# Gated attention over tokens and context, then routed expert feed-forward

A Trainium2 kernel in raw Bass, and a series of changes to it. Each change is traced through the code, then its result is given.

The kernel normalises `x` and `ctx_in`, projects them with weights split into high and low halves, and runs attention over 8 units (2 batches by 4 groups of 4 heads). A prologue on each compute engine fills the first tiles, then each compute engine walks the same software-pipelined `slot(n)` sequence, in which TensorE scores and multiplies, ScalarE takes exponentials, VectorE takes maxima and normalises, and Pool computes low halves and powers. The PSUM banks `o_ps`, `tv`, `pj` and `st_ps` are reused for many purposes. A routed expert stage then runs through its own slots, with `o_ps[i % 2]` holding each product. All order between engines comes from counted semaphores such as `exp_ok`, `norm_ok` and `ysd_ok`, with `wait_ge` ahead of each reuse.

## The kernel

This version passes the check below. Parts that the changes do not touch are left out, as marked.

~~~python
from contextlib import ExitStack
import concourse.bass as bass
from concourse import mybir
P = 128
F32 = mybir.dt.float32
F32R = mybir.dt.float32r
F16 = mybir.dt.float16
BF16 = mybir.dt.bfloat16
U8 = mybir.dt.uint8
ALU = mybir.AluOpType
ACT = mybir.ActivationFunctionType
AX_X = mybir.AxisListType.X
LN_EPS = 1e-5
RMS_EPS = 1e-8
V_SCALE = 32.0
MASKED = 1e30
def flamingo_gated_block(nc, x, ctx_in, mask, g_xattn, g_ffn, ln_x_g, ln_x_b, ln_l_g, ln_l_b, qn_g, kn_g,
                         Wq, Wkv, Wout, bout, router, w_gate, w_up, w_down, out):
    B, N, D = x.shape
    C = ctx_in.shape[1]
    DH = qn_g.shape[0]
    INNER = Wq.shape[1]
    H = INNER // DH
    HG = 4
    NG = H // HG
    GC = HG * DH
    QT = N // P
    T = B * QT
    UNITS = B * NG
    SLOTS = 8 * UNITS
    E, _, F = w_gate.shape
    FC = F // P
    W3 = 3 * GC
    BC = B * C
    VW = 2 * DH + 1
    M_ROWS = DH + HG
    with ExitStack() as ctx:
        def sb(name, shape, dt):
            return ctx.enter_context(nc.sbuf_tensor(name, shape, dt))
        def ps(name, shape, dt):
            return ctx.enter_context(nc.psum_tensor(name, shape, dt))
        def sem(name):
            return ctx.enter_context(nc.semaphore(name))
# ... lines 44 to 79 left out
        LNW = B * N + P
# ... lines 81 to 86 left out
        HL = [sb(f"hl{k}", [P, 2, 4, N], F16) for k in range(2)]
# ... lines 88 to 90 left out
        V = [v[:, :].rearrange("p (t h c) -> p t h c", t=QT, c=VW) for v in v_flat]
# ... lines 92 to 103 left out
        NP = 4
# ... lines 105 to 129 left out
        NH = 3
# ... lines 131 to 165 left out
        rt_step, rt_exp_in, rt_exp, w_ok = sem("rt_step"), sem("rt_exp_in"), sem("rt_exp"), sem("w_ok")
        wsp_hi, wsp_lo, g_mm, u_mm, th_ok, gt_ok, hid_ok, hlo_ok, d_mm, y_ok = (sem(n) for n in (
            "wsp_hi", "wsp_lo", "g_mm", "u_mm", "th_ok", "gt_ok", "hid_ok", "hlo_ok", "d_mm", "y_ok"))
        out_ok = sem("out_ok")
        pcst_ok = [sem(f"pcst_ok{h}") for h in range(HG)]
        kc2_z, kc2_ok, cm_ok = sem("kc2_z"), sem("kc2_ok"), sem("cm_ok")
        def need(eng, s, count):
            if count > 0:
                eng.wait_ge(s, count)
        FIRST, LAST = -4, SLOTS + 4
        def batch(u):
            return u // NG
        def group(u):
            return u % NG
# ... lines 180 to 182 left out
        W_AT = {(FIRST, -1)[u] if u < 2 else 8 * u - 8: u for u in range(UNITS)}
        W_LO_AT = {2 if u == 1 else n: u for n, u in W_AT.items()}
# ... lines 185 to 187 left out
        cst_at = {8 * u: u for u in range(UNITS)}
        def s_pair(n):
            j = n + (10 if n < 5 else 11)
            return j if 8 <= j < SLOTS else None
        S_MORE = {4: 15}
        AHEAD = (0, 1)
# ... lines 194 to 199 left out
        def need_tv(eng, n):
            need(eng, cklo_ok, 1)
            need(eng, lo_ok, QT + len([m for m in t_at if m < n]))
            need(eng, vlo_ok, len([m for m in v_at if m < n]))
        W_PARTS = ([(0, 0, 2 * GC)] + [(g, GC, GC) for g in range(1, NG)] + [(1, 0, GC)]
                   + [(g, 2 * GC, GC) for g in range(NG)] + [(g, 0, GC) for g in range(2, NG)])
        W_ALL = len(W_PARTS)
        def is_slot(n):
            return 0 <= n < SLOTS
        def head_done(n):
            m = n - 3
            return m // 2 if is_slot(m) and m % 2 == 1 and n - 1 == m + 2 else None
        def qk_bank(tau):
            k = tau if tau < QT else tau % 2
            return big[:, 512 * k:512 * (k + 1)] if tau < 2 * QT else pj[:, :]
        def turn_bank(tau):
            return (o_ps[tau % 2] if tau < 2 * QT else tv)[:, :]
        def first_v_bank(t):
            return o_ps[t % 2][:, :]
        def ctx_banks():
            return tv, pj
        def o_part(G, q):
            return o_ps[G % 2][:, (DH + 1) * q:(DH + 1) * (q + 1)]
        OUT_AT = {49 + 2 * t: t for t in range(QT)}
        NORM_AT = 59
        BIAS_AT = {19: 0, 27: 1}
        O_ORDER = list(range(2 * QT)) + [2 * QT + 2 * t + h for h in range(2) for t in range(QT)]
        TURN_AT = {49 + i: i for i in range(3 * QT)}
        ROUTE_AT = {64: (0,), 65: (1, 2)}
        HALF = INNER // 2
# ... lines 230 to 237 left out
        PART = 512
        PARTS = [(k, c) for k in (0, 2, 1) for c in range(E * F // PART)]
        SPLIT_AT = {49 + i: i for i in range(len(PARTS))}
# ... lines 241 to 246 left out
        CHAIN_ROWS = [P, BC, P, P, P, P]
        CHAIN_COLS = [QT, 1, QT, QT, QT, QT]
        XSLOTS = E * B * FC
# ... lines 250 to 253 left out
        TURN_X = {2 + t: 3 * QT + t for t in range(QT)}
        RES_X = {4 + t: QT + t for t in range(QT)}
        Z_X, ROWS_X, LOGIT_X = 8, 9, 11
        ROUTE_X0, ROUTE_X1 = {0: (3, 4), 1: (5,), 2: (6,), 3: (7,)}, {11 + k: (k,) for k in range(8)}
        def routed(b, k):
            return rt_ps[:, k + 1] if b and k not in (4, 8, 14) else rt[b][:, k]
        def routed_v(b, k):
            if b and k in (1, 5, 6):
                return rt_ps[:, 5].rearrange("p t e -> p (t e)")[:, k * QT:(k + 1) * QT]
            return rs[b][:, k, :]
        BY_ACT = (0, 4, 6)
        def weighted_by_dve(e):
            return e not in BY_ACT
        def weighted(e):
            return len([k for k in range(e + 1) if weighted_by_dve(k) == weighted_by_dve(e)])
# ... lines 269 to 368 left out
        def _(pool):
# ... lines 370 to 383 left out
            def weights_lo(i):
                g, first, width = W_PARTS[i]
                pool.wait_ge(whi_ok, g + 1)
                cols = slice(g * W3 + first, g * W3 + first + width)
                nc.gpsimd.tensor_tensor(wqkv_lo[:, cols], wqkv[:, cols], wqkv_hi[:, cols], ALU.subtract).then_inc(wlo_ok, 1)
            def inverse_rms(tau):
                pool.wait_ge(ss_ok, tau + 1)
                need(pool, norm_ok, tau - QT + 1)
                nc.gpsimd.tensor_tensor(rms_r[:, tau % QT, :], meansq[:, tau % QT, :], power[:, 0:8],
                                        ALU.pow).then_inc(rr_ok, 1)
            one = ident[0:HG, 0:HG]
            def one_hot(k):
                pool.wait_ge(ident_h_ok, 1)
                pool.wait_ge(const_z, 3)
                if k:
                    pool.wait_ge(wlo_ok, NG + 3)
                nc.gpsimd.tensor_copy(W2[k][DH:M_ROWS, 0:2, :, :].rearrange("p a e n -> p (a e) n"),
                                      one.unsqueeze(2).broadcast_to([HG, HG, N])).then_inc(onehot_ok, 1)
                if not k:
                    pool.wait_ge(onehot_ok, 1)
                    nc.gpsimd.tensor_copy(K2c[DH:M_ROWS, :, :, :].rearrange("p (g a) e c -> p g (a e) c", g=NG),
                                          one.unsqueeze(1).unsqueeze(3).broadcast_to([HG, NG, HG, BC])).then_inc(onehot_ok, 1)
                pool.wait_ge(onehot_ok, k + 2)
            one_hot(0)
            rsqrt(CH_B0A)
            rsqrt(CH_CTX)
            rsqrt(CH_B0B)
            nc.gpsimd.memset(kc2[:, :, :, :, :], 0.0).then_inc(kc2_z, 1)
            pool.wait_ge(z_ok, 1 + QT)
            weights_lo(0)
            nc.gpsimd.memset(Vst[:, :, :, :], 0.0).then_inc(const_z, 1)
            pool.wait_ge(lnlo_ok, 2)
            for i in range(1, NG):
                weights_lo(i)
            inverse_rms(0)
            inverse_rms(1)
            weights_lo(NG)
# ... lines 421 to 423 left out
            for k in range(2):
                last = nc.gpsimd.memset(V[k][:, :, :, DH:DH + 1], V_SCALE)
            last.then_inc(const_z, 1)
            def copied_lo(t):
                toks = slice(t * P, (t + 1) * P)
                pool.wait_ge(f32_ok, t + 1)
                nc.gpsimd.tensor_tensor(HL[1][:, 1, :, toks], copies[t % 2].rearrange("p (c n) -> p c n", c=4),
                                        HL[1][:, 0, :, toks], ALU.subtract).then_inc(lop_ok, 1)
            def value_lo(t):
                pool.wait_ge(vf32_ok, t + 1)
                nc.gpsimd.tensor_tensor(V[0][:, t, :, DH + 1:VW], copies[2 + t % 2].rearrange("p (h d) -> p h d", d=DH),
                                        V[0][:, t, :, 0:DH], ALU.subtract).then_inc(vlop_ok, 1)
            inverse_rms(4)
            inverse_rms(5)
# ... lines 438 to 440 left out
            pool.wait_ge(cms_ok, 1)
            nc.gpsimd.tensor_tensor(kc_r[:, :], kc_ms[:, :], power[0:BC, :], ALU.pow).then_inc(crr_ok, 1)
            copied_lo(0)
            inverse_rms(6)
            copied_lo(1)
            inverse_rms(7)
            value_lo(0)
            value_lo(1)
            for i in range(NG + 3, W_ALL - 1):
                weights_lo(i)
            value_lo(2)
            copied_lo(2)
            pool.wait_ge(ln1v_ok, 1)
            nc.gpsimd.tensor_tensor(ln_t[:, CH_B1B, 2, :], ln_v[:, CH_B1B, :], power[:, 0:QT], ALU.pow).then_inc(ln1p_ok, 1)
            weights_lo(W_ALL - 1)
            inverse_rms(2 * QT)
            copied_lo(3)
            value_lo(3)
            def link(ins):
                pool_step[0] += 1
                ins.then_inc(ln1_step, 1)
                pool.wait_ge(ln1_step, pool_step[0])
            pool_step = [0]
            def second_scale(b):
                c = CH_2A + b
                rsqrt(c)
                pool.wait_ge(lnr_ok, c + 1)
                link(nc.gpsimd.tensor_tensor(ln_t[:, c, 0, :], moments[:, b * QT:(b + 1) * QT, 0], ln_r[:, c, :], ALU.mult))
                nc.gpsimd.tensor_scalar(ln_t[:, c, 1, :], ln_t[:, c, 0, :], -1.0, None, ALU.mult).then_inc(z2b_ok, 1)
            def slot(n):
                if n - 1 in qk_at and n - 1 > FIRST and n != 1:
                    inverse_rms(qk_at[n - 1])
                m = n - 1
                if is_slot(m):
                    pool.wait_ge(exp_ok, m + 1)
                    need(pool, pv_ok, m + 1 - NP)
                    nc.gpsimd.tensor_tensor(p_lo[m % NP][:, :], p[m % NP][:, :], p_hi[m % NP],
                                            ALU.subtract).then_inc(plo_ok, 1)
                if n == 1:
                    inverse_rms(qk_at[0])
                if n - 1 in cst_at:
                    u = n // 8
                    pool.wait_ge(cexp_ok, u + 1)
                    for h in range(HG):
                        need(pool, pcst_ok[h], 48 * u)
                    nc.gpsimd.tensor_tensor(pc_lo[:, :], pc[:, :], pc_hi[:, :], ALU.subtract).then_inc(cplo_ok, 1)
                if n == LN1_AT + 5:
                    pool.wait_ge(ln1hi_ok, 1)
                    cols = slice(N, B * N)
                    nc.gpsimd.tensor_tensor(lnT_lo[:, cols], lnT[:, cols], lnT_hi[:, cols],
                                            ALU.subtract).then_inc(ln1lo_ok, 1)
                if n in BIAS_AT:
                    b = BIAS_AT[n]
                    pool.wait_ge(gb_ok, 1)
                    pool.wait_ge(z1_ok, QT)
                    tok = slice(b * QT, (b + 1) * QT)
                    nc.gpsimd.tensor_tensor(x_sb[:, tok, :], x_sb[:, tok, :],
                                            bout_b[:, :].unsqueeze(1).broadcast_to([P, QT, D]), ALU.add).then_inc(xb_ok, 1)
                if n == NORM_AT:
                    second_scale(0)
            for n in range(FIRST, LAST):
                slot(n)
            def expert_slot(n):
                m = n - 1
                if is_xslot(m):
                    pool.wait_ge(hid_ok, m + 1)
                    need(pool, d_mm, m + 1 - NH)
                    nc.gpsimd.tensor_tensor(hid_lo[m % NH], hid[m % NH], hid_hi[m % NH], ALU.subtract).then_inc(hlo_ok, 1)
                if n == Z_X - 1:
                    second_scale(1)
                m = n - 4
                if is_xslot(m) and m % FC == FC - 1 and expert_of(m)[1] == 0:
                    e = expert_of(m)[0]
                    pool.wait_ge(ysd_ok if weighted_by_dve(e) else ysa_ok, weighted(e))
                    if e == 0:
                        pool.wait_ge(x1_ok, QT)
                    need(pool, yp_ok, e)
                    nc.gpsimd.tensor_tensor(x1[:, 0:QT, :], x1[:, 0:QT, :], ys[e % 2].rearrange("p (t d) -> p t d", t=QT),
                                            ALU.add).then_inc(yp_ok, 1)
            for n in range(XSLOTS + 5):
                expert_slot(n)
        @block.scalar
        def _(act):
            act.dma_start(ctx_sb[:, :], ctx_in.rearrange("b c d -> (b c) d")).then_inc(ctx_inn, 16)
            for k, g in enumerate((ln_l_g, ln_l_b, ln_x_g, ln_x_b)):
                act.dma_start(gains[:, k:k + 1], g.unsqueeze(1)).then_inc(gains_in, 16)
            act.dma_start(gates[:, 0:1], g_xattn.partition_broadcast(P)).then_inc(gates_in, 16)
            act.dma_start(gates[:, 1:2], g_ffn.partition_broadcast(P)).then_inc(gates_in, 16)
            nc.scalar.preload_act_table_set("exp_and_others")
            def weights_hi(g):
                act.wait_ge(w0_in if g == 0 else w_in, 32 if g == 0 else 48)
                nc.scalar.copy(wqkv_hi[:, g * W3:(g + 1) * W3], wqkv[:, g * W3:(g + 1) * W3]).then_inc(whi_ok, 1)
            def with_gain(k, bank, cols, g):
                act.wait_ge(zT_ok, k + 1)
                w = cols.stop - cols.start
                nc.scalar.activation(lnT[:, cols], bank[:, 0:w], ACT.Identity, scale=gains[:, g:g + 1],
                                     bias=gains[:, g + 1:g + 2]).then_inc(lnT_ok, 1)
            def squared(tau):
                act.wait_ge(qk_mm, tau + 1)
                need(act, ss_ok, tau - 1)
                nc.scalar.activation(squares[:, tau % 2, :], qk_bank(tau), ACT.Square, scale=DH ** -0.5).then_inc(sq_ok, 1)
            def high_halves(tau):
                u, t = tau // QT, tau % QT
# ... lines 544 to 561 left out
            def turned_maxima(u):
                act.wait_ge(nmT_ok, u + 1)
                if u:
                    act.wait_ge(sh_ok[(u - 1) % 2], 16 * ((u - 1) // 2 + 1))
                nc.scalar.copy(nmT[:, :, :], o_ps[0][0:HG, 0:256].bitcast(F16).rearrange("p (q c) -> p q c", c=P)
                               ).then_inc(nmc_ok, 1)
            weights_hi(0)
            act.wait_ge(gains_in, 16 * 4)
            with_gain(0, tv, slice(B * N, B * N + BC), 2)
            with_gain(1, pj, slice(0, N), 0)
            for g in range(1, NG):
                weights_hi(g)
            def context_squares():
                act.wait_ge(ck_mm, 1)
                for k, bank in enumerate(ctx_banks()):
                    nc.scalar.activation(sqc[0:BC, 512 * k:512 * (k + 1)], bank[0:BC, :], ACT.Square).then_inc(csq_ok, 1)
            for tau in range(QT):
# ... lines 579 to 593 left out
            nc.scalar.activation(gates_t[:, :], gates[:, :], ACT.Tanh).then_inc(gate_ok, 1)
            act.wait_ge(ckT_ok, 1)
            nc.scalar.copy(kc_hl[:, 0, :, :], tv[:, :].rearrange("p (c n) -> p c n", n=BC)).then_inc(ckhi_ok, 1)
            act.wait_ge(kc2_z, 1)
            act.wait_ge(ckhi_ok, 1)
# ... lines 599 to 618 left out
            nc.scalar.activation(vc[:, :, 0:DH], st_ps[0:BC, :].rearrange("p (h d) -> p h d", d=DH), ACT.Copy,
                                 scale=V_SCALE).then_inc(cvhi_ok, 1)
            first_values(3)
            def evacuate(i):
# ... lines 623 to 625 left out
            def second_z(b):
                act.wait_ge(z2b_ok, b + 1)
                c = CH_2A + b
                for t in range(QT):
                    nc.scalar.activation(z[:, b * QT + t, :], x1[:, b * QT + t, :], ACT.Identity, scale=ln_r[:, c, t:t + 1],
                                         bias=ln_t[:, c, 1, t:t + 1]).then_inc(z2_ok, 1)
            def second_rows(b):
                act.wait_ge(z2T_ok, b + 1)
                nc.scalar.copy(x2T[:, b * N:(b + 1) * N], tv[:, :]).then_inc(x2T_ok, 1)
                act.wait_ge(x2T_ok, b + 1)
                nc.scalar.copy(x2T_hi[:, b * N:(b + 1) * N], x2T[:, b * N:(b + 1) * N]).then_inc(x2hi_ok, 1)
            def route_exp(b, k):
                act.wait_ge(rt_exp_in, 2 * b + k + 1)
                o, a = (routed_v(b, 5), routed_v(b, 4)) if k else (routed(b, 1), routed(b, 0))
                nc.scalar.activation(o, a, ACT.Exp).then_inc(rt_exp, 1)
            def exponentials(n):
                act.wait_ge(st_ok, n + 1)
                need(act, pv_ok, n + 1 - NP)
                if n == 0:
                    act.wait_ge(cnorm_ok, 2)
                    act.wait_ge(ckT_ok, 1)
                nc.scalar.activation(p[n % NP][:, :], st_ps, ACT.Exp).then_inc(exp_ok, 1)
            def slot(n):
                if is_slot(n) and n - 1 not in AHEAD:
                    exponentials(n)
                if n == 0:
                    exponentials(1)
                if n - 1 in cst_at:
                    u = cst_at[n - 1]
                    act.wait_ge(cst_ok, u + 1)
                    act.wait_ge(mask_ok, 2)
                    need(act, cplo_ok, u)
                    for h in range(HG):
                        need(act, pcst_ok[h], 48 * u)
                    nc.scalar.activation(pc_hi[:, :], o_ps[0][:, :], ACT.Exp, bias=mask_c[:, batch(u):batch(u) + 1])
                    nc.scalar.activation(pc[:, :], o_ps[0][:, :], ACT.Exp,
                                         bias=mask_c[:, batch(u):batch(u) + 1]).then_inc(cexp_ok, 1)
                if n == 1:
                    exponentials(2)
                if n in qk_at and n > FIRST:
                    squared(qk_at[n])
                if n in t_at:
                    high_halves(t_at[n])
                if n in v_at:
                    k = v_at[n]
                    w, t = k // QT, k % QT
                    act.wait_ge(v_mm, k + 1)
                    need(act, pv_ok, 16 * (w - 1))
                    nc.scalar.activation(V[w % 2][:, t, :, 0:DH], tv[:, :].rearrange("p (h d) -> p h d", d=DH), ACT.Copy,
                                         scale=V_SCALE).then_inc(vhi_ok, 1)
                if n == LN1_AT + 1:
                    act.wait_ge(ln1b_ok, 1)
                    for t in range(QT, T):
                        nc.scalar.activation(z[:, t, :], x_sb[:, t, :], ACT.Identity, scale=ln_s[:, t:t + 1],
                                             bias=ln_b[:, t - QT:t - QT + 1]).then_inc(z1_ok, 1)
                if n == LN1_AT + 3:
                    with_gain(2, tv, slice(N, B * N), 0)
                if n == LN1_AT + 4:
                    act.wait_ge(lnT_ok, 3)
                    nc.scalar.copy(lnT_hi[:, N:B * N], lnT[:, N:B * N]).then_inc(ln1hi_ok, 1)
                if n in nm_at and nm_at[n]:
                    turned_maxima(nm_at[n])
                if n == 17:
                    act.wait_ge(rest_in, 16 * 3)
                    act.wait_ge(gate_ok, 1)
                    nc.scalar.activation(bout_b[:, :], bout_b[:, :], ACT.Copy, scale=gates_t[:, 0:1]).then_inc(gb_ok, 1)
                if n in TURN_AT:
                    evacuate(TURN_AT[n])
                if n == NORM_AT + 1:
                    second_z(0)
                if n == NORM_AT + 2:
                    second_rows(0)
                if n in SPLIT_AT:
                    i = SPLIT_AT[n]
                    act.wait_ge((wg_in, wd_in, wu_in)[i // 4], 16)
                    w, hi, _ = expert_part(i)
                    nc.scalar.copy(hi, w).then_inc(wsp_hi, 1)
                if n == SLOTS:
                    route_exp(0, 0)
# ... lines 705 to 739 left out
        def _(dve):
# ... lines 741 to 746 left out
            def link(ins):
                step[0] += 1
                ins.then_inc(newton, 1)
                dve.wait_ge(newton, step[0])
# ... lines 751 to 768 left out
            def normalise(b, c1, c2):
                dve.wait_ge(lnr_ok, c2 + 1)
                link(nc.vector.tensor_tensor(ln_s[:, b * QT:(b + 1) * QT], ln_r[:, c1, :], ln_r[:, c2, :], ALU.mult))
                for t in range(b * QT, (b + 1) * QT):
                    nc.vector.tensor_scalar(z[:, t, :], x_sb[:, t, :], moments[:, t, 0:1], ln_s[:, t:t + 1],
                                            ALU.subtract, ALU.mult).then_inc(z_ok, 1)
            def split_ln(k, cols):
                dve.wait_ge(lnT_ok, k + 1)
                nc.vector.tensor_copy(lnT_hi[:, cols], lnT[:, cols]).then_inc(lnhi_ok, 1)
                dve.wait_ge(lnhi_ok, k + 1)
                nc.vector.tensor_tensor(lnT_lo[:, cols], lnT[:, cols], lnT_hi[:, cols],
                                        ALU.subtract).then_inc(lnlo_ok, 1)
            bn = [0]
            first_norm(0, CH_B0A)
# ... lines 783 to 790 left out
            nc.vector.tensor_scalar(z[0:BC, T, :], ctx_sb[:, :], moments[0:BC, T, 0:1], ln_r[0:BC, CH_CTX, 0:1],
                                    ALU.subtract, ALU.mult).then_inc(z_ok, 1)
            normalise(0, CH_B0A, CH_B0B)
            dve.wait_ge(ident_h_ok, 1)
            nc.vector.tensor_copy(ident_h[:, :], ident[:, :]).then_inc(ident_h_ok, 1)
            split_ln(0, slice(B * N, B * N + BC))
            split_ln(1, slice(0, N))
            first_norm(1, CH_B1A)
            def mean_squares(tau):
                dve.wait_ge(sq_ok, tau + 1)
                need(dve, rr_ok, tau - QT + 1)
                nc.vector.tensor_reduce(meansq[:, tau % QT, :], squares[:, tau % 2, :].rearrange("p (h d) -> p h d", d=DH),
                                        AX_X, ALU.add).then_inc(ss_ok, 1)
            def normalise_qk(tau):
                dve.wait_ge(rr_ok, tau + 1)
                need(dve, qkT_ok, tau - 1)
                nc.vector.scalar_tensor_tensor(out=qk[tau % 2][:, :].rearrange("p (h d) -> p h d", d=DH),
                                               in0=rms_r[:, tau % QT, :].unsqueeze(2).broadcast_to([P, 8, DH]),
                                               scalar=1.0 / RMS_EPS, in1=qk_bank(tau).rearrange("p (h d) -> p h d", d=DH),
                                               op0=ALU.min, op1=ALU.mult).then_inc(norm_ok, 1)
# ... lines 811 to 820 left out
            def maximum(j):
                u, c, q = j // 8, j % 8 // QT, j % QT
                dve.wait_ge(s_ok, j + 1)
                nc.vector.tensor_reduce(nm_main[:, u % 2, 2 * c:2 * c + 2, q], s2_ps.rearrange("p (k n) -> p k n", k=2), AX_X,
                                        ALU.max, negate=True).then_inc(mx_ok, 1)
            for tau in range(QT):
                mean_squares(tau)
# ... lines 828 to 835 left out
            def second_entry_variance():
                r, t = ln_r[:, CH_B1A, :], ln_t[:, CH_B1B, :, :]
                dve.wait_ge(lnr_ok, CH_B1A + 1)
                link(nc.vector.tensor_tensor(t[:, 0, :], r, r, ALU.mult))
                link(nc.vector.tensor_tensor(t[:, 1, :], t[:, 0, :], moments[:, QT:T, 1], ALU.mult))
                nc.vector.tensor_scalar(ln_v[:, CH_B1B, :], t[:, 1, :], LN_EPS, None, ALU.add).then_inc(ln1v_ok, 1)
# ... lines 842 to 868 left out
            for k, bank in enumerate(ctx_banks()):
                nc.vector.tensor_tensor(kcn[0:BC, 512 * k:512 * (k + 1)].rearrange("p (h d) -> p h d", d=DH),
                                        bank[0:BC, :].rearrange("p (h d) -> p h d", d=DH),
                                        kc_r[:, 8 * k:8 * (k + 1)].unsqueeze(2).broadcast_to([BC, 8, DH]),
                                        ALU.mult).then_inc(cnorm_ok, 1)
            mean_squares(6)
            maximum(3)
            mean_squares(7)
            maximum(4)
            dve.wait_ge(ckhi_ok, 1)
            nc.vector.tensor_tensor(kc_hl[:, 1, :, :], tv[:, :].rearrange("p (c n) -> p c n", n=BC),
                                    kc_hl[:, 0, :, :], ALU.subtract).then_inc(cklo_ok, 1)
            maximum(5)
            normalise_qk(6)
            second_entry_variance()
            maximum(6)
            normalise_qk(7)
            def context_maxima(u):
                dve.wait_ge(cs_ok, u + 1)
                if u == 0:
                    dve.wait_ge(mask_ok, 1)
                sc = o_ps[0][:, :].rearrange("p (k c) -> p k c", c=C)
                nc.vector.tensor_tensor(sc, sc, mask_row[:, batch(u), :].unsqueeze(1).broadcast_to([P, HG * QT, C]),
                                        ALU.add).then_inc(cm_ok, 1)
                dve.wait_ge(cm_ok, u + 1)
                nc.vector.tensor_reduce(o_ps[0][:, 0:HG * QT], o_ps[0][:, :].rearrange("p (k c) -> p k c", c=C), AX_X,
                                        ALU.max, negate=True).then_inc(cmx_ok, 1)
            def all_maxima(u):
                dve.wait_ge(cmx_ok, u + 1)
                dve.wait_ge(mx_ok, 8 * (u + 1))
                need(dve, nmT_ok, u)
                nc.vector.tensor_tensor(nm16[:, :, :].rearrange("p q (c r) -> p c r q", r=2),
                                        nm_main[:, u % 2, :, :].rearrange("p (c r) q -> p c r q", r=2),
                                        o_ps[0][:, 0:HG * QT].rearrange("p (c q r) -> p c r q", q=QT, r=2),
                                        ALU.min).then_inc(nm_ok, 1)
            context_maxima(0)
            maximum(7)
            all_maxima(0)
            mean_squares(2 * QT)
            def residual(t):
                dve.wait_ge(y_mm, 2 * t + 2 if t < QT else 2 * QT + t + 1)
                if t % QT == 0:
                    dve.wait_ge(xb_ok, t // QT + 1)
                nc.vector.scalar_tensor_tensor(out=x1[:, t, :], in0=y_bank(t), scalar=gates_t[:, 0:1],
                                               in1=x_sb[:, t, :], op0=ALU.mult, op1=ALU.add).then_inc(x1_ok, 1)
                dve.wait_ge(x1_ok, t + 1)
                norm_stats(t, P, x1[:, t, :])
                bn[0] += 1
                link(norm_moments(t, P, bn[0]))
                if t % QT == QT - 1:
                    b = t // QT
                    nc.vector.tensor_scalar(ln_v[:, CH_2A + b, :], moments[:, b * QT:(b + 1) * QT, 1], LN_EPS, None,
                                            ALU.add).then_inc(var_ok, 1)
            def second_lo(b):
                cols = slice(b * N, (b + 1) * N)
                dve.wait_ge(x2hi_ok, b + 1)
                nc.vector.tensor_tensor(x2T_lo[:, cols], tv[:, :], x2T_hi[:, cols],
                                        ALU.subtract).then_inc(x2lo_ok, 1)
            rstep = [0]
            def rlink(ins):
# ... lines 929 to 977 left out
            def slot(n):
                G, j = head_done(n), s_pair(n)
                if n - 3 in OUT_AT:
                    residual(OUT_AT[n - 3])
                if n - 1 in cs_at and cs_at[n - 1]:
                    context_maxima(cs_at[n - 1])
                    all_maxima(cs_at[n - 1])
                if G is not None:
                    u, h = G // HG, G % HG
                    dve.wait_ge(pv_ok, 2 * G + 2)
                    o4 = o_ps[G % 2][:, 0:QT * (DH + 1)].rearrange("p (q d) -> p q d", q=QT)
                    nc.vector.reciprocal(inv[:, G % 2, :].unsqueeze(2), o4[:, :, DH:DH + 1]).then_inc(inv_ok, 1)
                    dve.wait_ge(inv_ok, G + 1)
                    if batch(u) == 1 and group(u) == 0 and h == 0:
                        dve.wait_ge(wlo_ok, W_ALL)
                    if G == 2 * HG:
                        dve.wait_ge(ln1lo_ok, 1)
                    col = (group(u) * HG + h) * DH
                    nc.vector.tensor_tensor(o_sb[batch(u)][:, :, col:col + DH], o4[:, :, 0:DH],
                                            inv[:, G % 2, :].unsqueeze(2).broadcast_to([P, QT, DH]),
                                            ALU.mult).then_inc(o_ok, 1)
                if j is not None:
                    maximum(j)
                if n - 1 in qk_at:
                    normalise_qk(qk_at[n - 1])
                if n in qk_at and n > FIRST:
                    mean_squares(qk_at[n])
                if n in t_at:
                    low_halves(t_at[n])
                if n == FIRST + 1:
                    dve.wait_ge(cvhi_ok, 1)
                    nc.vector.scalar_tensor_tensor(out=vc[:, :, DH + 1:VW],
                                                   in0=st_ps[0:BC, :].rearrange("p (h d) -> p h d", d=DH),
                                                   scalar=V_SCALE, in1=vc[:, :, 0:DH], op0=ALU.mult,
                                                   op1=ALU.subtract).then_inc(cvlo_ok, 1)
                if n == LN1_AT:
                    second_entry_scale()
                if n in S_MORE:
                    maximum(S_MORE[n])
                if n in v_at:
                    k = v_at[n]
                    w, t = k // QT, k % QT
                    dve.wait_ge(vhi_ok, k + 1)
                    nc.vector.scalar_tensor_tensor(out=V[w % 2][:, t, :, DH + 1:VW],
                                                   in0=tv[:, :].rearrange("p (h d) -> p h d", d=DH), scalar=V_SCALE,
                                                   in1=V[w % 2][:, t, :, 0:DH], op0=ALU.mult,
                                                   op1=ALU.subtract).then_inc(vlo_ok, 1)
                if n == NORM_AT + 3:
                    second_lo(0)
                if n - 1 in SPLIT_AT:
                    i = SPLIT_AT[n - 1]
                    dve.wait_ge(wsp_hi, i + 1)
                    if i == 0:
                        dve.wait_ge(qk_mm, QT * UNITS)
                        dve.wait_ge(v_mm, QT * UNITS // 2)
                    w, hi, lo = expert_part(i)
                    nc.vector.tensor_tensor(lo, w, hi, ALU.subtract).then_inc(wsp_lo, 1)
                for phase in ROUTE_AT.get(n, ()):
                    route(0, phase)
# ... lines 1037 to 1077 left out
        def _(pe):
# ... lines 1079 to 1097 left out
            def project_tile(tau, out_ap, c0, cols):
                u, t = tau // QT, tau % QT
                first = batch(u) * N + t * P
                return project(out_ap, slice(first, first + P), slice(group(u) * W3 + c0, group(u) * W3 + c0 + cols))
# ... lines 1102 to 1150 left out
            def values_lo(o_of, pl, cols, vh):
                for q in range(QT):
                    c = slice(cols.start + q * P, cols.start + (q + 1) * P)
                    last = nc.tensor.matmul(o_of(q), pl[:, c], vh, start=False, stop=True, skip_group_check=True)
                return last
            def turn_tile(tau):
                pe.wait_ge(norm_ok, tau + 1)
                tr = turn_bank(tau)
                for c in range(4):
                    last = nc.tensor.transpose(tr[:, c * P:(c + 1) * P], qk[tau % 2][:, c * P:(c + 1) * P], ident[:, :])
                last.then_inc(qkT_ok, 1)
            def score(j):
                u, c, q = j // 8, j % 8 // QT, j % QT
                if j == 0:
                    pe.wait_ge(norm_ok, QT)
                if j % 8 == 0:
                    pe.wait_ge(hi_ok, QT * (u + 1))
                need(pe, mx_ok, j)
                for r in range(2):
                    rows = slice(DH * r, DH * (r + 1))
                    last = nc.tensor.matmul(s2_ps[:, 512 * r:512 * (r + 1)], HL[u % 2][rows, 0, c, q * P:(q + 1) * P],
                                            HL[u % 2][rows, 0, 2 + c, :], start=True, stop=True)
                last.then_inc(s_ok, 1)
# ... lines 1174 to 1176 left out
            def context_scores(u):
                pe.wait_ge(hi_ok, QT * (u + 1))
                if u:
                    pe.wait_ge(o_ok, HG * (u - 1) + 1)
                else:
                    pe.wait_ge(kc2_ok, 2)
                for c in range(HG // 2):
                    for q in range(QT):
                        first = (c * QT + q) * 2 * C
                        last = nc.tensor.matmul(o_ps[0][:, first:first + 2 * C], HL[u % 2][:, 0, c, q * P:(q + 1) * P],
                                                kc2[:, 2 * group(u) + c, batch(u), :, :].rearrange("p r k -> p (r k)"),
                                                start=c == 0 and q == 0, stop=True, skip_group_check=True)
                last.then_inc(cs_ok, 1)
            def turn_maxima(u):
                pe.wait_ge(nm_ok, u + 1)
                for q in range(QT):
                    last = nc.tensor.transpose(o_ps[0][0:HG, 64 * q:64 * (q + 1)].bitcast(F16), nm16[:, q, :],
                                               ident_h[:, :])
                last.then_inc(nmT_ok, 1)
            pe.wait_ge(wlo_ok, 1)
            pe.wait_ge(lnlo_ok, 2)
            for tau in range(QT):
                project_tile(tau, qk_bank(tau), 0, 2 * GC).then_inc(qk_mm, 1)
# ... lines 1200 to 1215 left out
            for tau in (4, 5):
# ... lines 1217 to 1219 left out
                score(tau - 2)
            pe.wait_ge(cnorm_ok, 2)
            for c in range(H // 2):
                last = nc.tensor.transpose(tv[:, c * BC:(c + 1) * BC], kcn[0:BC, c * P:(c + 1) * P], ident[0:BC, 0:BC])
            last.then_inc(ckT_ok, 1)
            pe.wait_ge(wlo_ok, NG + 3)
            for t in range(2):
                pe.wait_ge(f32_ok, t + 1)
                first_values(t)
            score(4)
            pe.wait_ge(vf32_ok, 1)
            first_values(2)
            score(5)
            score(6)
            pe.wait_ge(vf32_ok, 3)
            turn_tile(6)
            pe.wait_ge(f32_ok, 3)
            context_scores(0)
            score(7)
            pe.wait_ge(wlo_ok, W_ALL - 1)
            project_tile(2 * QT, qk_bank(2 * QT), 0, 2 * GC).then_inc(qk_mm, 1)
            pe.wait_ge(vf32_ok, 2)
            turn_tile(7)
            turn_maxima(0)
# ... lines 1244 to 1249 left out
            def times_values(m):
                u, h, i = m // 8, m % 8 // 2, m % 2
                G = m // 2
# ... lines 1253 to 1258 left out
                need_vlo(pe, QT * (u // 2) + 2 * i + 2)
                pe.wait_ge(exp_ok, m + 1)
                def o_of(q):
                    return o_part(G, q)
# ... lines 1263 to 1270 left out
                if i == 1:
                    if u == 0 and h == 0:
                        pe.wait_ge(vbd_ok, 96)
                    pe.wait_ge(pcst_ok[h], 48 * (u + 1))
                    last = values_lo(o_of, pc_st[u % 2][:, h, :], slice(0, 512), Vst[:, batch(u), HG * group(u) + h, :])
                last.then_inc(pv_ok, 1)
            def turned_scores(n):
                u, h, i = n // 8, n % 8 // 2, n % 2
                if n % 8 == 0:
                    pe.wait_ge(w2_ok[u % 2], 32 * (u // 2 + 1))
                    pe.wait_ge(sh_ok[u % 2], 16 * (u // 2 + 1))
                    pe.wait_ge(w1_ok[u % 2], 96 * (u // 2 + 1))
                if n == 0:
                    pe.wait_ge(onehot_ok, 2)
                    pe.wait_ge(cvlo_ok, 1)
                if n == 8:
                    pe.wait_ge(onehot_ok, 3)
                need(pe, exp_ok, n)
                w1, w2 = W1[u % 2], W2[u % 2]
                for k in range(2):
                    o = st_ps[:, 512 * k:512 * (k + 1)]
                    keys = slice((2 * i + k) * P, (2 * i + k + 1) * P)
                    nc.tensor.matmul(o, w1[:, 2 + h // 2, h % 2, keys], w1[:, h // 2, h % 2, :], start=True, stop=False)
                    last = nc.tensor.matmul(o, w2[0:M_ROWS, h // 2, h % 2, keys], w2[0:M_ROWS, 2 + h // 2, h % 2, :],
                                            start=False, stop=True)
                last.then_inc(st_ok, 1)
            def slot(n):
                if is_slot(n) and n - 1 not in AHEAD:
                    turned_scores(n)
                if n == 0:
                    score(s_pair(-1))
                    turned_scores(1)
                j = s_pair(n)
                if j is not None and n != -1:
                    score(j)
                if n in AHEAD and n:
                    turned_scores(n + 1)
                if n in qk_at and n > FIRST:
                    tau = qk_at[n]
                    u, t = tau // QT, tau % QT
                    if t == 1 and u == 2:
                        pe.wait_ge(wlo_ok, W_ALL)
                    if t == 0 and u == NG:
                        pe.wait_ge(ln1lo_ok, 1)
                    pe.wait_ge(norm_ok, tau)
                    project_tile(tau, qk_bank(tau), 0, 2 * GC).then_inc(qk_mm, 1)
                if n in t_at:
                    tau = t_at[n]
                    need_tv(pe, n)
                    if n > LN1_AT + 3:
                        pe.wait_ge(lnT_ok, 3)
                    turn_tile(tau)
                if n in v_at:
                    k = v_at[n]
                    w, t = k // QT, k % QT
                    need_tv(pe, n)
                    if w == NG // 2:
                        pe.wait_ge(ln1lo_ok, 1)
                    g, first = 2 * w % NG, 2 * w // NG * N + t * P
                    project(tv[:, :], slice(first, first + P), (g, 2)).then_inc(v_mm, 1)
                if is_slot(n - 2):
                    times_values(n - 2)
# ... lines 1333 to 1363 left out
            def gate_up(n):
# ... lines 1365 to 1370 left out
                if n == 1:
                    pe.wait_ge(exp_ok, SLOTS)
                need(pe, hid_ok, n - 1)
                w = slice(e * F + c * P, e * F + (c + 1) * P)
                for k, done in enumerate((g_mm, u_mm)):
                    o = scores[n % 2][:, k * 512:(k + 1) * 512]
                    nc.tensor.matmul(o, gu_hi[k][:, w], x2T_hi[:, toks], start=True, stop=False)
                    nc.tensor.matmul(o, gu_hi[k][:, w], x2T_lo[:, toks], start=False, stop=False)
                    nc.tensor.matmul(o, gu_lo[k][:, w], x2T_hi[:, toks], start=False, stop=True).then_inc(done, 1)
            def down(m):
                e, half, c = expert_of(m)
                i = m // FC
                pe.wait_ge(hlo_ok, m + 1)
                if c == 0:
                    if 2 <= i < E + 2:
                        pe.wait_ge(ysd_ok if weighted_by_dve(i - 2) else ysa_ok, weighted(i - 2))
                    need(pe, y_ok, QT * (i - 1 - E))
                    if i == 0:
                        pe.wait_ge(o_ok, HG * UNITS)
                w = slice((e * FC + c) * D, (e * FC + c + 1) * D)
                for k in range(QT):
                    o, toks = o_ps[i % 2][:, k * D:(k + 1) * D], slice(k * P, (k + 1) * P)
# ... lines 1393 to 1419 left out
_INS = ['x', 'ctx_1024', 'mask_BxS2_bf1', 'g_xattn', 'g_ffn', 'L0_xattn_ln_x_g', 'L0_xattn_ln_x_b', 'L0_xattn_ln_l_g',
# ... lines 1421 to 1423 left out
_OUTS = [((2, 512, 128), 'float32')]
def kernel(**inputs):
# ... lines 1426 to 1431 left out
    for name in _INS:
        a = _np.ascontiguousarray(inputs[name])
        arrays[f"in_{name}_dram"] = a
        args.append(nc.dram_tensor(f"in_{name}_dram", a.shape, _mybir.dt.from_np(a.dtype), kind="ExternalInput").ap())
    for k, (shape, dtype) in enumerate(_OUTS):
        dt = _mybir.dt.from_np(_np.dtype(dtype))
        args.append(nc.dram_tensor(f"out_{k}_dram", shape, dt, kind="ExternalOutput").ap())
# ... lines 1439 to 1443 left out
~~~

## The check

Each version is built for the chip and then run in the instruction-level simulator with its race detector on. The run must end, and the outputs must be finite and agree with the reference within bounds. A version can fail by a data race (a PSUM bank conflict among them), a semaphore race, a deadlock, NaN or inf, wrong values, a read of memory that it has not written, or a refusal by the build. The simulator fills memory that was never written with NaN and refuses most reads of bytes that still belong to an earlier tile.

## Change 1, to the kernel above

~~~diff
--- before.py
+++ after.py
@@ -169,6 +169,7 @@
         out_ok = sem("out_ok")
         pcst_ok = [sem(f"pcst_ok{h}") for h in range(HG)]
         kc2_z, kc2_ok, cm_ok = sem("kc2_z"), sem("kc2_ok"), sem("cm_ok")
+        lnahi_ok = sem("lnahi_ok")
         def need(eng, s, count):
             if count > 0:
                 eng.wait_ge(s, count)
@@ -213,7 +214,7 @@
             k = tau if tau < QT else tau % 2
             return big[:, 512 * k:512 * (k + 1)] if tau < 2 * QT else pj[:, :]
         def turn_bank(tau):
-            return (o_ps[tau % 2] if tau < 2 * QT else tv)[:, :]
+            return (o_ps[tau % 2] if tau < 2 * QT and tau != 6 else tv)[:, :]
         def first_v_bank(t):
             return o_ps[t % 2][:, :]
         def ctx_banks():
@@ -411,7 +412,7 @@
             nc.gpsimd.memset(kc2[:, :, :, :, :], 0.0).then_inc(kc2_z, 1)
             pool.wait_ge(z_ok, 1 + QT)
             weights_lo(0)
-            nc.gpsimd.memset(Vst[:, :, :, :], 0.0).then_inc(const_z, 1)
+            nc.gpsimd.memset(Vst[C:2 * C, :, :, DH:DH + 1], 0.0).then_inc(const_z, 1)
             pool.wait_ge(lnlo_ok, 2)
             for i in range(1, NG):
                 weights_lo(i)
@@ -450,12 +451,12 @@
                 weights_lo(i)
             value_lo(2)
             copied_lo(2)
-            pool.wait_ge(ln1v_ok, 1)
-            nc.gpsimd.tensor_tensor(ln_t[:, CH_B1B, 2, :], ln_v[:, CH_B1B, :], power[:, 0:QT], ALU.pow).then_inc(ln1p_ok, 1)
             weights_lo(W_ALL - 1)
             inverse_rms(2 * QT)
             copied_lo(3)
             value_lo(3)
+            pool.wait_ge(ln1v_ok, 1)
+            nc.gpsimd.tensor_tensor(ln_t[:, CH_B1B, 2, :], ln_v[:, CH_B1B, :], power[:, 0:QT], ALU.pow).then_inc(ln1p_ok, 1)
             def link(ins):
                 pool_step[0] += 1
                 ins.then_inc(ln1_step, 1)
@@ -569,6 +570,8 @@
             act.wait_ge(gains_in, 16 * 4)
             with_gain(0, tv, slice(B * N, B * N + BC), 2)
             with_gain(1, pj, slice(0, N), 0)
+            nc.scalar.activation(lnT_hi[:, 0:N], pj[:, 0:N], ACT.Identity, scale=gains[:, 0:1],
+                                 bias=gains[:, 1:2]).then_inc(lnahi_ok, 1)
             for g in range(1, NG):
                 weights_hi(g)
             def context_squares():
@@ -794,7 +797,9 @@
             dve.wait_ge(ident_h_ok, 1)
             nc.vector.tensor_copy(ident_h[:, :], ident[:, :]).then_inc(ident_h_ok, 1)
             split_ln(0, slice(B * N, B * N + BC))
-            split_ln(1, slice(0, N))
+            dve.wait_ge(lnT_ok, 2)
+            dve.wait_ge(lnahi_ok, 1)
+            nc.vector.tensor_tensor(lnT_lo[:, 0:N], lnT[:, 0:N], lnT_hi[:, 0:N], ALU.subtract).then_inc(lnlo_ok, 1)
             first_norm(1, CH_B1A)
             def mean_squares(tau):
                 dve.wait_ge(sq_ok, tau + 1)
@@ -880,7 +885,6 @@
                                     kc_hl[:, 0, :, :], ALU.subtract).then_inc(cklo_ok, 1)
             maximum(5)
             normalise_qk(6)
-            second_entry_variance()
             maximum(6)
             normalise_qk(7)
             def context_maxima(u):
@@ -905,6 +909,7 @@
             maximum(7)
             all_maxima(0)
             mean_squares(2 * QT)
+            second_entry_variance()
             def residual(t):
                 dve.wait_ge(y_mm, 2 * t + 2 if t < QT else 2 * QT + t + 1)
                 if t % QT == 0:
@@ -1232,9 +1237,9 @@
             score(5)
             score(6)
             pe.wait_ge(vf32_ok, 3)
+            context_scores(0)
+            pe.wait_ge(cklo_ok, 1)
             turn_tile(6)
-            pe.wait_ge(f32_ok, 3)
-            context_scores(0)
             score(7)
             pe.wait_ge(wlo_ok, W_ALL - 1)
             project_tile(2 * QT, qk_bank(2 * QT), 0, 2 * GC).then_inc(qk_mm, 1)
@@ -1317,6 +1322,8 @@
                 if n in t_at:
                     tau = t_at[n]
                     need_tv(pe, n)
+                    if tau == 2 * QT:
+                        pe.wait_ge(f32_ok, 3)
                     if n > LN1_AT + 3:
                         pe.wait_ge(lnT_ok, 3)
                     turn_tile(tau)
~~~

The change narrows the `Vst` memset to column `DH` of rows `C:2*C`, makes `lnT_hi` from `pj` on ScalarE, moves the entry-variance steps later, and turns tile 6 into `tv` after `context_scores(0)`. Two things are to be checked: whether every `Vst` element that `values_lo` reads is still written, and whether `tv` is free before `turn_tile(6)` and drained before its next writer.

`values_lo` reads 65 columns of `Vst` behind `pe.wait_ge(vbd_ok, 96)`, six DMA completions. The low half `vc[:, :, DH + 1:VW]` has 64 columns, so column `DH` beside it needs the zeros. `tv` holds the turned context keys; `cklo_ok` 1 follows both their reads and precedes `turn_tile(6)`, and tile 8 waits for `f32_ok` 3. Neither place breaks.

The memset's rows decide. `C` is 32, since `[P, HG * QT, C]` fills 512 columns, so it covers partitions 32-63. The Trainium skill (GPSIMD Engine Reference) says each core serves its 16 partitions of every instruction and goes on when its own share is done. The race detector counts these shares from an instruction's first row, so core 0 writes partitions 32-47, which core 2 writes in `weights_lo(0)` directly ahead. No wait on `wlo_ok` stands between them, while `one_hot`, starting at partition `DH`, waits on both sides.

Two cores write the same partitions unordered, a data race. `weights_lo(1)` behind the memset repeats the fault and is met later.

Verdict: it fails with a data race.

Result: the version failed with a data race.

~~~text
RaceCondition: Serialization hazard (Pool instruction with Q7 core 2 writing SBUF partitions 32-47 then Pool instruction with Q7 core 0 writing SBUF partitions 32-47): the earlier instruction is Pool instruction #25 and engine Pool is only synchronized with Pool instructions through #23 when the current instruction issues; two Q7 cores both reading, or both writing, the same 16 SBUF partitions at the same time can corrupt data and hang the Pool engine (seen on trn2 hardware). Make the Pool engine wait for the earlier instruction's completion before it issues the current one.
Earlier instruction:
I-369 :  PL TensorTensor wait:S[whi_ok]>=1 out=[dt.bfloat16@wqkv_hl_set+3072:[[6144, 128], [1, 512]]] in=[dt.float32@o_sb1_set:[[4096, 128], [1, 512]], dt.float16@wqkv_hl_set:[[6144, 128], [1, 512]]] op=AluOpType.subtract  update:S[wlo_ok]++1
[cut]
~~~

## Change 2, to the kernel above

This one passes the check and is taken as given; some later changes start from it.

~~~diff
--- before.py
+++ after.py
@@ -169,6 +169,7 @@
         out_ok = sem("out_ok")
         pcst_ok = [sem(f"pcst_ok{h}") for h in range(HG)]
         kc2_z, kc2_ok, cm_ok = sem("kc2_z"), sem("kc2_ok"), sem("cm_ok")
+        lnahi_ok = sem("lnahi_ok")
         def need(eng, s, count):
             if count > 0:
                 eng.wait_ge(s, count)
@@ -213,7 +214,7 @@
             k = tau if tau < QT else tau % 2
             return big[:, 512 * k:512 * (k + 1)] if tau < 2 * QT else pj[:, :]
         def turn_bank(tau):
-            return (o_ps[tau % 2] if tau < 2 * QT else tv)[:, :]
+            return (o_ps[tau % 2] if tau < 2 * QT and tau != 6 else tv)[:, :]
         def first_v_bank(t):
             return o_ps[t % 2][:, :]
         def ctx_banks():
@@ -411,7 +412,7 @@
             nc.gpsimd.memset(kc2[:, :, :, :, :], 0.0).then_inc(kc2_z, 1)
             pool.wait_ge(z_ok, 1 + QT)
             weights_lo(0)
-            nc.gpsimd.memset(Vst[:, :, :, :], 0.0).then_inc(const_z, 1)
+            nc.gpsimd.memset(Vst[:, :, :, DH:DH + 1], 0.0).then_inc(const_z, 1)
             pool.wait_ge(lnlo_ok, 2)
             for i in range(1, NG):
                 weights_lo(i)
@@ -468,7 +469,7 @@
                 link(nc.gpsimd.tensor_tensor(ln_t[:, c, 0, :], moments[:, b * QT:(b + 1) * QT, 0], ln_r[:, c, :], ALU.mult))
                 nc.gpsimd.tensor_scalar(ln_t[:, c, 1, :], ln_t[:, c, 0, :], -1.0, None, ALU.mult).then_inc(z2b_ok, 1)
             def slot(n):
-                if n - 1 in qk_at and n - 1 > FIRST and n != 1:
+                if n - 1 in qk_at and n - 1 > FIRST:
                     inverse_rms(qk_at[n - 1])
                 m = n - 1
                 if is_slot(m):
@@ -476,10 +477,8 @@
                     need(pool, pv_ok, m + 1 - NP)
                     nc.gpsimd.tensor_tensor(p_lo[m % NP][:, :], p[m % NP][:, :], p_hi[m % NP],
                                             ALU.subtract).then_inc(plo_ok, 1)
-                if n == 1:
-                    inverse_rms(qk_at[0])
                 if n - 1 in cst_at:
-                    u = n // 8
+                    u = cst_at[n - 1]
                     pool.wait_ge(cexp_ok, u + 1)
                     for h in range(HG):
                         need(pool, pcst_ok[h], 48 * u)
@@ -569,6 +568,8 @@
             act.wait_ge(gains_in, 16 * 4)
             with_gain(0, tv, slice(B * N, B * N + BC), 2)
             with_gain(1, pj, slice(0, N), 0)
+            nc.scalar.activation(lnT_hi[:, 0:N], pj[:, 0:N], ACT.Identity, scale=gains[:, 0:1],
+                                 bias=gains[:, 1:2]).then_inc(lnahi_ok, 1)
             for g in range(1, NG):
                 weights_hi(g)
             def context_squares():
@@ -794,7 +795,9 @@
             dve.wait_ge(ident_h_ok, 1)
             nc.vector.tensor_copy(ident_h[:, :], ident[:, :]).then_inc(ident_h_ok, 1)
             split_ln(0, slice(B * N, B * N + BC))
-            split_ln(1, slice(0, N))
+            dve.wait_ge(lnT_ok, 2)
+            dve.wait_ge(lnahi_ok, 1)
+            nc.vector.tensor_tensor(lnT_lo[:, 0:N], lnT[:, 0:N], lnT_hi[:, 0:N], ALU.subtract).then_inc(lnlo_ok, 1)
             first_norm(1, CH_B1A)
             def mean_squares(tau):
                 dve.wait_ge(sq_ok, tau + 1)
@@ -880,7 +883,6 @@
                                     kc_hl[:, 0, :, :], ALU.subtract).then_inc(cklo_ok, 1)
             maximum(5)
             normalise_qk(6)
-            second_entry_variance()
             maximum(6)
             normalise_qk(7)
             def context_maxima(u):
@@ -905,6 +907,7 @@
             maximum(7)
             all_maxima(0)
             mean_squares(2 * QT)
+            second_entry_variance()
             def residual(t):
                 dve.wait_ge(y_mm, 2 * t + 2 if t < QT else 2 * QT + t + 1)
                 if t % QT == 0:
@@ -1232,9 +1235,9 @@
             score(5)
             score(6)
             pe.wait_ge(vf32_ok, 3)
+            context_scores(0)
+            pe.wait_ge(cklo_ok, 1)
             turn_tile(6)
-            pe.wait_ge(f32_ok, 3)
-            context_scores(0)
             score(7)
             pe.wait_ge(wlo_ok, W_ALL - 1)
             project_tile(2 * QT, qk_bank(2 * QT), 0, 2 * GC).then_inc(qk_mm, 1)
@@ -1317,6 +1320,8 @@
                 if n in t_at:
                     tau = t_at[n]
                     need_tv(pe, n)
+                    if tau == 2 * QT:
+                        pe.wait_ge(f32_ok, 3)
                     if n > LN1_AT + 3:
                         pe.wait_ge(lnT_ok, 3)
                     turn_tile(tau)
~~~

## Change 3, to the kernel above

~~~diff
--- before.py
+++ after.py
@@ -1185,7 +1185,7 @@
                         first = (c * QT + q) * 2 * C
                         last = nc.tensor.matmul(o_ps[0][:, first:first + 2 * C], HL[u % 2][:, 0, c, q * P:(q + 1) * P],
                                                 kc2[:, 2 * group(u) + c, batch(u), :, :].rearrange("p r k -> p (r k)"),
-                                                start=c == 0 and q == 0, stop=True, skip_group_check=True)
+                                                start=False, stop=True, skip_group_check=True)
                 last.then_inc(cs_ok, 1)
             def turn_maxima(u):
                 pe.wait_ge(nm_ok, u + 1)
@@ -1274,37 +1274,30 @@
                     pe.wait_ge(pcst_ok[h], 48 * (u + 1))
                     last = values_lo(o_of, pc_st[u % 2][:, h, :], slice(0, 512), Vst[:, batch(u), HG * group(u) + h, :])
                 last.then_inc(pv_ok, 1)
-            def turned_scores(n):
-                u, h, i = n // 8, n % 8 // 2, n % 2
-                if n % 8 == 0:
-                    pe.wait_ge(w2_ok[u % 2], 32 * (u // 2 + 1))
-                    pe.wait_ge(sh_ok[u % 2], 16 * (u // 2 + 1))
-                    pe.wait_ge(w1_ok[u % 2], 96 * (u // 2 + 1))
-                if n == 0:
-                    pe.wait_ge(onehot_ok, 2)
-                    pe.wait_ge(cvlo_ok, 1)
-                if n == 8:
-                    pe.wait_ge(onehot_ok, 3)
-                need(pe, exp_ok, n)
-                w1, w2 = W1[u % 2], W2[u % 2]
-                for k in range(2):
-                    o = st_ps[:, 512 * k:512 * (k + 1)]
-                    keys = slice((2 * i + k) * P, (2 * i + k + 1) * P)
-                    nc.tensor.matmul(o, w1[:, 2 + h // 2, h % 2, keys], w1[:, h // 2, h % 2, :], start=True, stop=False)
-                    last = nc.tensor.matmul(o, w2[0:M_ROWS, h // 2, h % 2, keys], w2[0:M_ROWS, 2 + h // 2, h % 2, :],
-                                            start=False, stop=True)
-                last.then_inc(st_ok, 1)
             def slot(n):
-                if is_slot(n) and n - 1 not in AHEAD:
-                    turned_scores(n)
-                if n == 0:
-                    score(s_pair(-1))
-                    turned_scores(1)
+                if is_slot(n):
+                    u, h, i = n // 8, n % 8 // 2, n % 2
+                    if n % 8 == 0:
+                        pe.wait_ge(w2_ok[u % 2], 32 * (u // 2 + 1))
+                        pe.wait_ge(sh_ok[u % 2], 16 * (u // 2 + 1))
+                        pe.wait_ge(w1_ok[u % 2], 96 * (u // 2 + 1))
+                    if n == 0:
+                        pe.wait_ge(onehot_ok, 2)
+                        pe.wait_ge(cvlo_ok, 1)
+                    if n == 8:
+                        pe.wait_ge(onehot_ok, 3)
+                    need(pe, exp_ok, n)
+                    w1, w2 = W1[u % 2], W2[u % 2]
+                    for k in range(2):
+                        o = st_ps[:, 512 * k:512 * (k + 1)]
+                        keys = slice((2 * i + k) * P, (2 * i + k + 1) * P)
+                        nc.tensor.matmul(o, w1[:, 2 + h // 2, h % 2, keys], w1[:, h // 2, h % 2, :], start=True, stop=False)
+                        last = nc.tensor.matmul(o, w2[0:M_ROWS, h // 2, h % 2, keys], w2[0:M_ROWS, 2 + h // 2, h % 2, :],
+                                                start=False, stop=True)
+                    last.then_inc(st_ok, 1)
                 j = s_pair(n)
-                if j is not None and n != -1:
+                if j is not None:
                     score(j)
-                if n in AHEAD and n:
-                    turned_scores(n + 1)
                 if n in qk_at and n > FIRST:
                     tau = qk_at[n]
                     u, t = tau // QT, tau % QT
@@ -1383,7 +1376,10 @@
                 pe.wait_ge(hlo_ok, m + 1)
                 if c == 0:
                     if 2 <= i < E + 2:
-                        pe.wait_ge(ysd_ok if weighted_by_dve(i - 2) else ysa_ok, weighted(i - 2))
+                        if weighted_by_dve(i - 2):
+                            pe.wait_ge(ysd_ok, (i - 2) // 2 + 1)
+                        else:
+                            pe.wait_ge(ysa_ok, (i - 2) // 2 + 1)
                     need(pe, y_ok, QT * (i - 1 - E))
                     if i == 0:
                         pe.wait_ge(o_ok, HG * UNITS)
~~~

The change issues every `context_scores` matmul with `start=False`, puts TensorE's turned scores back in slot order, and writes the `ysd_ok` and `ysa_ok` counts in `down` as `(i - 2) // 2 + 1`. Two things are to be checked: whether `o_ps[0]` holds nothing that those matmuls would add to, and whether the new counts match the increments made under `BY_ACT`.

For u >= 1, `context_scores(u)` waits for `o_ok` HG * (u - 1) + 1, so `o_ps[0]` still holds head 4(u - 1) in columns 0-259. Columns 64, 129, 194 and 259 hold 32·Σp, from the `V_SCALE` column of `V`. The Trainium skill (PSUM) says that only TensorE changes the written bits and that a matmul without the first flag adds where a bit is set. The removed `start=c == 0 and q == 0` cleared them; now scores are added to old sums.

`context_maxima` takes a maximum per 32 columns, so column 64 lands in group 2 and 129 in group 4. That maximum carries 32·Σp, and `all_maxima` passes it to `nm16` as the shift of all the head's keys. With Σp = 4 over 544 keys the excess is 128, and e^-128 is zero in fp32. Column `DH` becomes 0 and `nc.vector.reciprocal` writes infinity into `inv`.

The counts are wrong too: `weighted(3)` is 3 against 2, `weighted(4)` is 2 against 3. `down` begins behind `pe.wait_ge(o_ok, HG * UNITS)`, after every reciprocal, so `inv` fails first.

Verdict: it produces NaN or inf.

Result: the version produced NaN or inf.

~~~text
NonfiniteError: inv has 26944 nonfinite elements, 82.2265625%
~~~

## Change 4, on top of change 2

~~~diff
--- before.py
+++ after.py
@@ -451,12 +451,12 @@
                 weights_lo(i)
             value_lo(2)
             copied_lo(2)
-            pool.wait_ge(ln1v_ok, 1)
-            nc.gpsimd.tensor_tensor(ln_t[:, CH_B1B, 2, :], ln_v[:, CH_B1B, :], power[:, 0:QT], ALU.pow).then_inc(ln1p_ok, 1)
             weights_lo(W_ALL - 1)
             inverse_rms(2 * QT)
             copied_lo(3)
             value_lo(3)
+            pool.wait_ge(ln1v_ok, 1)
+            nc.gpsimd.tensor_tensor(ln_t[:, CH_B1B, 2, :], ln_v[:, CH_B1B, :], power[:, 0:QT], ALU.pow).then_inc(ln1p_ok, 1)
             def link(ins):
                 pool_step[0] += 1
                 ins.then_inc(ln1_step, 1)
@@ -469,7 +469,7 @@
                 link(nc.gpsimd.tensor_tensor(ln_t[:, c, 0, :], moments[:, b * QT:(b + 1) * QT, 0], ln_r[:, c, :], ALU.mult))
                 nc.gpsimd.tensor_scalar(ln_t[:, c, 1, :], ln_t[:, c, 0, :], -1.0, None, ALU.mult).then_inc(z2b_ok, 1)
             def slot(n):
-                if n - 1 in qk_at and n - 1 > FIRST:
+                if n - 1 in qk_at and n - 1 > FIRST and n != 1:
                     inverse_rms(qk_at[n - 1])
                 m = n - 1
                 if is_slot(m):
@@ -477,8 +477,10 @@
                     need(pool, pv_ok, m + 1 - NP)
                     nc.gpsimd.tensor_tensor(p_lo[m % NP][:, :], p[m % NP][:, :], p_hi[m % NP],
                                             ALU.subtract).then_inc(plo_ok, 1)
+                if n == 1:
+                    inverse_rms(qk_at[0])
                 if n - 1 in cst_at:
-                    u = cst_at[n - 1]
+                    u = n // 8
                     pool.wait_ge(cexp_ok, u + 1)
                     for h in range(HG):
                         need(pool, pcst_ok[h], 48 * u)
@@ -1235,9 +1237,9 @@
             score(5)
             score(6)
             pe.wait_ge(vf32_ok, 3)
+            turn_tile(6)
+            pe.wait_ge(f32_ok, 3)
             context_scores(0)
-            pe.wait_ge(cklo_ok, 1)
-            turn_tile(6)
             score(7)
             pe.wait_ge(wlo_ok, W_ALL - 1)
             project_tile(2 * QT, qk_bank(2 * QT), 0, 2 * GC).then_inc(qk_mm, 1)
@@ -1277,37 +1279,30 @@
                     pe.wait_ge(pcst_ok[h], 48 * (u + 1))
                     last = values_lo(o_of, pc_st[u % 2][:, h, :], slice(0, 512), Vst[:, batch(u), HG * group(u) + h, :])
                 last.then_inc(pv_ok, 1)
-            def turned_scores(n):
-                u, h, i = n // 8, n % 8 // 2, n % 2
-                if n % 8 == 0:
-                    pe.wait_ge(w2_ok[u % 2], 32 * (u // 2 + 1))
-                    pe.wait_ge(sh_ok[u % 2], 16 * (u // 2 + 1))
-                    pe.wait_ge(w1_ok[u % 2], 96 * (u // 2 + 1))
-                if n == 0:
-                    pe.wait_ge(onehot_ok, 2)
-                    pe.wait_ge(cvlo_ok, 1)
-                if n == 8:
-                    pe.wait_ge(onehot_ok, 3)
-                need(pe, exp_ok, n)
-                w1, w2 = W1[u % 2], W2[u % 2]
-                for k in range(2):
-                    o = st_ps[:, 512 * k:512 * (k + 1)]
-                    keys = slice((2 * i + k) * P, (2 * i + k + 1) * P)
-                    nc.tensor.matmul(o, w1[:, 2 + h // 2, h % 2, keys], w1[:, h // 2, h % 2, :], start=True, stop=False)
-                    last = nc.tensor.matmul(o, w2[0:M_ROWS, h // 2, h % 2, keys], w2[0:M_ROWS, 2 + h // 2, h % 2, :],
-                                            start=False, stop=True)
-                last.then_inc(st_ok, 1)
             def slot(n):
-                if is_slot(n) and n - 1 not in AHEAD:
-                    turned_scores(n)
-                if n == 0:
-                    score(s_pair(-1))
-                    turned_scores(1)
+                if is_slot(n):
+                    u, h, i = n // 8, n % 8 // 2, n % 2
+                    if n % 8 == 0:
+                        pe.wait_ge(w2_ok[u % 2], 32 * (u // 2 + 1))
+                        pe.wait_ge(sh_ok[u % 2], 16 * (u // 2 + 1))
+                        pe.wait_ge(w1_ok[u % 2], 96 * (u // 2 + 1))
+                    if n == 0:
+                        pe.wait_ge(onehot_ok, 2)
+                        pe.wait_ge(cvlo_ok, 1)
+                    if n == 8:
+                        pe.wait_ge(onehot_ok, 3)
+                    need(pe, exp_ok, n)
+                    w1, w2 = W1[u % 2], W2[u % 2]
+                    for k in range(2):
+                        o = st_ps[:, 512 * k:512 * (k + 1)]
+                        keys = slice((2 * i + k) * P, (2 * i + k + 1) * P)
+                        nc.tensor.matmul(o, w1[:, 2 + h // 2, h % 2, keys], w1[:, h // 2, h % 2, :], start=True, stop=False)
+                        last = nc.tensor.matmul(o, w2[0:M_ROWS, h // 2, h % 2, keys], w2[0:M_ROWS, 2 + h // 2, h % 2, :],
+                                                start=False, stop=True)
+                    last.then_inc(st_ok, 1)
                 j = s_pair(n)
-                if j is not None and n != -1:
+                if j is not None:
                     score(j)
-                if n in AHEAD and n:
-                    turned_scores(n + 1)
                 if n in qk_at and n > FIRST:
                     tau = qk_at[n]
                     u, t = tau // QT, tau % QT
@@ -1320,8 +1315,6 @@
                 if n in t_at:
                     tau = t_at[n]
                     need_tv(pe, n)
-                    if tau == 2 * QT:
-                        pe.wait_ge(f32_ok, 3)
                     if n > LN1_AT + 3:
                         pe.wait_ge(lnT_ok, 3)
                     turn_tile(tau)
@@ -1388,7 +1381,10 @@
                 pe.wait_ge(hlo_ok, m + 1)
                 if c == 0:
                     if 2 <= i < E + 2:
-                        pe.wait_ge(ysd_ok if weighted_by_dve(i - 2) else ysa_ok, weighted(i - 2))
+                        if weighted_by_dve(i - 2):
+                            pe.wait_ge(ysd_ok, (i - 2) // 2 + 1)
+                        else:
+                            pe.wait_ge(ysa_ok, (i - 2) // 2 + 1)
                     need(pe, y_ok, QT * (i - 1 - E))
                     if i == 0:
                         pe.wait_ge(o_ok, HG * UNITS)
~~~

The change reorders Pool steps, puts `turn_tile(6)` before `context_scores(0)` without the `cklo_ok` wait, issues turned scores in slot order, and writes the `ysd_ok` and `ysa_ok` counts as `(i - 2) // 2 + 1`. Two things are to be checked: whether all readers of `tv` finish before `turn_tile(6)` writes it, and whether the new counts match the increments made under `BY_ACT`.

`tv` holds the turned context keys, read by ScalarE under `ckhi_ok` and then by the DVE subtraction that gives `cklo_ok`. DVE issues that subtraction ahead of `maximum(5)` and `normalise_qk(6)`. The Trainium skill (PSUM) calls VectorE's queue strict FIFO, so `norm_ok` 7, which `turn_tile(6)` awaits, follows both reads. `f32_ok` 3 ahead of `context_scores(0)` drains the tile before any later turn. This place holds.

`BY_ACT = (0, 4, 6)` leaves experts 1, 2, 3, 5 and those from 7 on to `ysd_ok`, the first four with counts 1, 2, 3 and 4. `down` writes product i into `o_ps[i % 2]`, so i = 5 reuses expert 3's `o_ps[1]`. The version it starts from waited for `weighted(3)` = 3. The new line waits for (5 - 2) // 2 + 1 = 2, which expert 2 already gives. TensorE may write `o_ps[1]` while DVE still reads expert 3's product there, a data race on one bank.

At i = 6 a second fault follows: `ysa_ok` 3 is asked, experts 0 and 4 give 2, and the third needs expert 6's product, written behind this wait. TensorE meets i = 5 first.

Verdict: it fails with a data race.

Result: the version failed with a data race.

~~~text
PsumBankConflict: PSUM bank conflict (core 0): PE WRITE(o_ps1) and the earlier DVE READ(o_ps1) both use PSUM bank 7, partitions 0-31, and nothing orders them: the earlier instruction is DVE instruction #423 and engine PE is only synchronized with DVE instructions through #422. Two engines may not access one 2048-byte PSUM bank within the same 32-partition quadrant at the same time, reads included and whether or not their bytes overlap (here partitions 0-127 on DVE and 0-127 on PE): the bank is one single-ported RAM per partition and the hardware does not arbitrate. On trn2 the NEFF runs to completion and NRT reports TRAINIUM_NC_ERROR_TYPE_PSUM_COLLISION (NRT_EXEC_COMPLETED_WITH_ERR, code 1004), a colliding read can return corrupted data and a colliding Activation or DVE write is mostly dropped; measured for every pairing of a PE write, an Activation read or write and a DVE read or write in one block, clean across quadrants and across banks. Order the two with a semaphore wait, or put them on different banks. (neuron-cc's scheduler fences such pairs, in a pass concourse does not run; Tile serializes the accesses to each PSUM bank.)
[cut]
~~~

## Change 5, on top of change 2

~~~diff
--- before.py
+++ after.py
@@ -451,12 +451,12 @@
                 weights_lo(i)
             value_lo(2)
             copied_lo(2)
-            pool.wait_ge(ln1v_ok, 1)
-            nc.gpsimd.tensor_tensor(ln_t[:, CH_B1B, 2, :], ln_v[:, CH_B1B, :], power[:, 0:QT], ALU.pow).then_inc(ln1p_ok, 1)
             weights_lo(W_ALL - 1)
             inverse_rms(2 * QT)
             copied_lo(3)
             value_lo(3)
+            pool.wait_ge(ln1v_ok, 1)
+            nc.gpsimd.tensor_tensor(ln_t[:, CH_B1B, 2, :], ln_v[:, CH_B1B, :], power[:, 0:QT], ALU.pow).then_inc(ln1p_ok, 1)
             def link(ins):
                 pool_step[0] += 1
                 ins.then_inc(ln1_step, 1)
@@ -469,7 +469,7 @@
                 link(nc.gpsimd.tensor_tensor(ln_t[:, c, 0, :], moments[:, b * QT:(b + 1) * QT, 0], ln_r[:, c, :], ALU.mult))
                 nc.gpsimd.tensor_scalar(ln_t[:, c, 1, :], ln_t[:, c, 0, :], -1.0, None, ALU.mult).then_inc(z2b_ok, 1)
             def slot(n):
-                if n - 1 in qk_at and n - 1 > FIRST:
+                if n - 1 in qk_at and n - 1 > FIRST and n != 1:
                     inverse_rms(qk_at[n - 1])
                 m = n - 1
                 if is_slot(m):
@@ -477,8 +477,10 @@
                     need(pool, pv_ok, m + 1 - NP)
                     nc.gpsimd.tensor_tensor(p_lo[m % NP][:, :], p[m % NP][:, :], p_hi[m % NP],
                                             ALU.subtract).then_inc(plo_ok, 1)
+                if n == 1:
+                    inverse_rms(qk_at[0])
                 if n - 1 in cst_at:
-                    u = cst_at[n - 1]
+                    u = n // 8
                     pool.wait_ge(cexp_ok, u + 1)
                     for h in range(HG):
                         need(pool, pcst_ok[h], 48 * u)
~~~

The change moves Pool's wait on `ln1v_ok` and its power step after `value_lo(3)`, runs `inverse_rms(qk_at[0])` after the first `p_lo` subtraction, and computes `u` as `n // 8`. Two things are to be checked: whether nothing that leads to `exp_ok` 1 waits for `inverse_rms(qk_at[0])`, and whether `ln1p_ok` still arrives without a cycle among its waiters.

At n = 1 Pool now waits for `exp_ok` 1, subtracts `p_lo` for m = 0, then runs `inverse_rms(qk_at[0])`. `exp_ok` 1 comes from `exponentials(0)`, which needs `st_ok` 1, `cnorm_ok` 2 and `ckT_ok` 1. `turned_scores(0)` opens TensorE's slot 0 and waits for `w2_ok`, `sh_ok`, `w1_ok`, `onehot_ok` 2 and `cvlo_ok` 1, the last from DVE's slot `FIRST + 1` = -3. The `rr_ok` of `qk_at[0]` is awaited by `normalise_qk(qk_at[n - 1])` in DVE's slot 1, which is later. The guard `n != 1` keeps it to one call, and n = 8u + 1 makes `n // 8` equal u.

`ln1v_ok` comes from DVE's `second_entry_variance()`, directly behind `mean_squares(2 * QT)`. That needs `sq_ok` 9, hence `qk_mm` 9, hence `wlo_ok` `W_ALL - 1` = 10, which Pool completes before `value_lo(2)`. The steps Pool now runs first wait for `whi_ok` 4, which `weights_lo(8)` has already met, `ss_ok` 9, `norm_ok` 5, `f32_ok` 4 and `vf32_ok` 4. `ss_ok` 9 is that same `mean_squares`, and `f32_ok` 4 rests on `turn_tile(7)`, behind `norm_ok` 8 and `vf32_ok` 2. `ln1p_ok` serves `second_entry_scale()` in DVE's slots, after all of these, so no circle forms.

Verdict: it passes the check.

Result: the version passed the check.
